# A change to a kernel

A Trainium2 kernel in raw Bass. Each change is traced through the code before it is run; then its result is given, and at the end why.

## The inputs

From the reference program:

~~~python
kernel_name = 'mk_gnn_ffn_d2_gnn_r32_024f51'
~~~

The reference program's inputs, by name, type and shape:

~~~text
x: float32 [3125, 256]
src: int32 [50000]
dst: int32 [50000]
edge_attr_32: float32 [50000, 32]
L0_gnn_We0: float32 [32, 64]
L0_gnn_be0: float32 [64]
L0_gnn_We1: float32 [32, 64]
L0_gnn_be1: float32 [64]
L0_gnn_Wo0: float32 [256]
L0_gnn_bo0: float32 []
L0_gnn_Wo1: float32 [256]
L0_gnn_bo1: float32 []
L0_gnn_Wg0: float32 [256, 256]
L0_gnn_as0: float32 [4, 64]
L0_gnn_ad0: float32 [4, 64]
L0_gnn_Wge0: float32 [64, 256]
L0_gnn_ae0: float32 [4, 64]
L0_gnn_bg0: float32 [256]
L0_gnn_Wg1: float32 [256, 256]
L0_gnn_as1: float32 [1, 256]
L0_gnn_ad1: float32 [1, 256]
L0_gnn_Wge1: float32 [64, 256]
L0_gnn_ae1: float32 [1, 256]
L0_gnn_bg1: float32 [256]
L0_ffn_gate_w: float32 [256, 8]
L0_ffn_gate_b: float32 [8]
L0_ffn_w1: float32 [8, 256, 1024]
L0_ffn_b1: float32 [8, 1024]
L0_ffn_w2: float32 [8, 1024, 256]
L0_ffn_b2: float32 [8, 256]
L1_gnn_lin_w: float32 [1, 256]
L1_gnn_lin_b: float32 [1]
L1_ffn_W_fx: float32 [256, 512]
L1_ffn_b_fx: float32 [512]
L1_ffn_W_x: float32 [256, 512]
L1_ffn_b_x: float32 [512]
L1_ffn_W_slice: float32 [64, 64]
L1_ffn_b_slice: float32 [64]
L1_ffn_W_q: float32 [64, 64]
L1_ffn_W_k: float32 [64, 64]
L1_ffn_W_v: float32 [64, 64]
L1_ffn_W_out: float32 [512, 256]
L1_ffn_b_out: float32 [256]
L1_ffn_temperature: float32 [1, 8, 1, 1]
~~~

## The kernel

This version passes the check below. Parts that the changes do not touch are left out, as marked.

~~~python
from contextlib import ExitStack
import concourse.bass as bass
from concourse import mybir
P = 128
N, E, D = 3125, 50000, 256
NB = -(-N // P)
NP = NB * P
# ... lines 8 to 14 stand in the diff
ROW = 260
BIG = 1.0e30
LN_EPS = 1e-5
SLOPE = 0.2
NE, CAP, SLOTS, FF = 8, -(-5 * N // (4 * 8)), 512, 1024
HOPS = 5
SH, SD, SG = 8, 64, 64
ALU = mybir.AluOpType
ACT = mybir.ActivationFunctionType
AX = mybir.AxisListType.X
F32, I32, F16, BF16 = mybir.dt.float32, mybir.dt.int32, mybir.dt.float16, mybir.dt.bfloat16
def after(count):
    return count + 1
class Linked:
    def __init__(self, eng, sem, base=0):
        self.eng, self.sem, self.base, self.n = eng, sem, base, 0
    def __call__(self, instruction):
        self.n += 1
        instruction.then_inc(self.sem, 1)
        self.eng.wait_ge(self.sem, after(self.base + self.n))
class Space:
    def __init__(self, nc, ctx, tag):
        self.nc, self.ctx, self.tag, self.sems, self.from_zero = nc, ctx, tag, [], []
        ctx.callback(self.close)
    def close(self):
        self.nc.clear_and_free_semaphores(self.sems + self.from_zero)
    def block(self):
        self.arm()
        self.nc.all_engine_barrier()
        return self.nc.Block()
    def arm(self):
        for sem in self.sems:
            self.nc.gpsimd.sem_inc(sem, 1)
    def sb(self, name, shape, dt=F32):
        return self.ctx.enter_context(self.nc.sbuf_tensor(f"{self.tag}_{name}", shape, dt))
    def ps(self, name, shape=(P, 512), dt=F32):
        return self.ctx.enter_context(self.nc.psum_tensor(f"{self.tag}_{name}", list(shape), dt))
    def sem(self, name):
        self.sems.append(self.nc.alloc_semaphore(f"{self.tag}_{name}"))
        return self.sems[-1]
    def pool_sem(self, name):
        self.from_zero.append(self.nc.alloc_semaphore(f"{self.tag}_{name}"))
        return self.from_zero[-1]
def at(ap, i):
    s = ap[:, bass.ds(i, 1)] if len(ap.shape) == 2 else ap[:, bass.ds(i, 1), :]
    return s if len(ap.shape) == 2 else s.rearrange("p a f -> p (a f)")
def across(row, width):
    return row.rearrange("(a n) -> a n", a=1).to_broadcast([P, width])
def constants(nc, g):
    with ExitStack() as ctx:
        s = Space(nc, ctx, "cst")
        zero = s.sb("zero", [P, 2048])
        made, filled = s.sem("made"), s.sem("filled")
# ... lines 68 to 95 left out
def graph_tables(nc, g, io):
    with ExitStack() as ctx:
        s = Space(nc, ctx, "grf")
        GRP = 8
        dst_i = s.sb("dst_i", [P, ET], I32)
        digit = s.sb("digit", [P, ET], I32)
# ... lines 102 to 109 left out
        loaded, linked, hot, used = s.sem("loaded"), s.sem("linked"), s.sem("hot"), s.sem("used")
        counted, summed, table, rooted = s.sem("counted"), s.sem("summed"), s.sem("table"), s.sem("rooted")
        have = s.sem("have")
        with s.block() as block:
            @block.sync
            def _(sp):
                sp.dma_start(dst_i[:, :], io["dst_cols"]).then_inc(loaded, 16)
                sp.dma_start(g.src_i[:, :], io["src_cols"]).then_inc(loaded, 16)
            @block.vector
            def _(dve):
# ... lines 120 to 129 left out
                with dve.Fori(0, ET // GRP) as i:
                    dve.wait_ge(used, after(i))
                    nc.vector.tensor_tensor(
                        oh_low[:, bass.ds((i % 2) * GRP, GRP), :], count16[:, :].unsqueeze(1).to_broadcast([P, GRP, P]),
                        low[:, bass.ds(i * GRP, GRP)].unsqueeze(2).to_broadcast([P, GRP, P]), ALU.is_equal)
                    nc.vector.tensor_tensor(
                        oh_high[:, bass.ds((i % 2) * GRP, GRP), :],
                        count16[:, 0:NB].unsqueeze(1).to_broadcast([P, GRP, NB]),
                        high[:, bass.ds(i * GRP, GRP)].unsqueeze(2).to_broadcast([P, GRP, NB]),
                        ALU.is_equal).then_inc(hot, 1)
# ... lines 140 to 171 left out
            def _(pe):
                pe.wait_ge(hot, after(1))
                nc.tensor.matmul(hist[:, 0:NB], zero16[:, :], oh_high[:, 0, :], start=True, stop=False,
                                 skip_group_check=True)
                with pe.Fori(0, ET // GRP) as i:
                    pe.wait_ge(hot, after(i + 1))
# ... lines 178 to 187 left out
def inverse_root(dve, link, out, var, root, half):
    link(dve.reciprocal(out, root))
    link(dve.tensor_tensor(half, out, out, ALU.mult))
    link(dve.tensor_tensor(half, half, var, ALU.mult))
    link(dve.tensor_scalar(half, half, -0.5, 1.5, ALU.mult, ALU.add))
    link(dve.tensor_tensor(out, out, half, ALU.mult))
class Norm:
    def __init__(self, s):
        self.stats, self.pair = s.sb("stats", [P, NB, 6]), s.sb("pair", [P, NB, 2])
        self.mean, self.var = s.sb("mean", [P, NB]), s.sb("var", [P, NB])
        self.root, self.half, self.rstd = (s.sb(n, [P, NB]) for n in ("root", "half", "rstd"))
        self.varied, self.rooted = s.sem("varied"), s.sem("rooted")
    def on_vector(self, dve, sem, x):
        with dve.Fori(0, NB) as b:
# ... lines 202 to 211 left out
        inverse_root(dve, link, self.rstd[:, :], self.var[:, :], self.root[:, :], self.half[:, :])
# ... lines 213 to 217 left out
def pairs(eng, body):
    with eng.Fori(0, NB // 2) as j:
# ... lines 220 to 222 left out
def project_nodes(nc, g, io, layer, x_in, normalise):
# ... lines 224 to 226 left out
    with ExitStack() as ctx:
# ... lines 228 to 248 left out
        with s.block() as block:
            @block.sync
            def _(sp):
# ... lines 252 to 257 left out
                def body(blocks):
                    if normalise:
                        for b, i, j in blocks:
                            sp.wait_ge(fed[i], after(j + 1))
                            sp.dma_start(g.x_norm[bass.ds(b * P, P), :], xs[i][:, :]).then_inc(kept[i], 16)
                    for b, i, j in blocks:
                        sp.wait_ge(m_read[i], after(j + 1))
                        sp.dma_start(g.hx_rows[bass.ds(b * P, P), :], full[i][:, :]).then_inc(stored[i], 16)
# ... lines 266 to 269 left out
                for i, turns in ((0, -(-NB // 2)), (1, NB // 2)):
                    sp.wait_ge(stored[i], after(16 * turns))
                    if normalise:
                        sp.wait_ge(kept[i], after(16 * turns))
# ... lines 274 to 339 left out
def edge_terms(s, g, io, banks):
    COLS = 8
    WIDE = COLS * P // 2
    HT = sum(HEADS)
# ... lines 344 to 346 left out
        return room[0:rows, used[0] - width:used[0]]
    ea = part(2 * COLS * P, ED).rearrange("f (i c) -> f i c", i=2)
    we, be = part(2 * PH, ED), part(1)
    wge, ae, v = part(D), part(D), part(HT)
    hid = [part(WIDE) for i in range(2)]
    terms = part(HT * ET).rearrange("p (h j) -> p h j", h=HT)
    up, down = banks[0:2], banks[2]
    wts, linked, ready, out_done = (s.sem(n) for n in ("e_wts", "e_linked", "e_ready", "e_out_done"))
    came = [s.sem(f"e_came{i}") for i in range(2)]
    upped, activated, downed, copied = (s.sem(n) for n in ("upped", "activated", "downed", "copied"))
    turns = ET // COLS
    def on_sync(sp):
        for n in range(2):
            lo, hi = n * PH, (n + 1) * PH
            sp.dma_start(we[:, lo:hi], io[f"L0_gnn_We{n}"]).then_inc(wts, 16)
            sp.dma_start(be[lo:hi, :], io[f"L0_gnn_be{n}"].rearrange("(p a) -> p a", a=1)).then_inc(wts, 16)
            sp.dma_start(wge[lo:hi, :], io[f"L0_gnn_Wge{n}"]).then_inc(wts, 16)
            sp.dma_start(ae[lo:hi, :], io[f"L0_gnn_ae{n}"].rearrange("h f -> (h f)").rearrange(
                "(a n) -> a n", a=1).to_broadcast([PH, D])).then_inc(wts, 16)
        def load(j, i):
            sp.dma_start(ea[:, i, :], io["edge_attr"][:, bass.ds(j * COLS, COLS), :].rearrange(
                "f j p -> f (j p)")).then_inc(came[i], 16)
        load(0, 0)
        load(1, 1)
        with sp.Fori(0, turns // 2 - 1) as j:
            sp.wait_ge(upped, after(4 * j + 2))
            load(2 * j + 2, 0)
            sp.wait_ge(upped, after(4 * j + 4))
            load(2 * j + 3, 1)
        sp.wait_ge(upped, after(2 * (turns - 2)))
        load(turns - 1, 0)
        sp.wait_ge(copied, after(turns))
        sp.dma_start(g.edge_terms, terms[:, :, :]).then_inc(out_done, 16)
        sp.wait_ge(out_done, after(16))
    def on_vector(dve):
        link = Linked(dve, linked)
        dve.wait_ge(wts, after(16 * 8))
        link(dve.memset(v[:, :], 0.0))
        link(dve.tensor_tensor(wge[:, :], wge[:, :], ae[:, :], ALU.mult))
        for n, lo in ((0, 0), (1, HEADS[0])):
            link(dve.tensor_reduce(v[n * PH:(n + 1) * PH, lo:lo + HEADS[n]],
                                   wge[n * PH:(n + 1) * PH, :].rearrange("p (h f) -> p h f", h=HEADS[n]),
                                   AX, ALU.add))
        dve.sem_inc(ready, 1)
        with dve.Fori(0, turns) as j:
            dve.wait_ge(downed, after(2 * j + 2))
            dve.tensor_copy(terms[:, :, bass.ds(j * COLS, COLS)],
                            down[:, 0:COLS * HT].rearrange("p (c h) -> p h c", h=HT)).then_inc(copied, 1)
    def on_scalar(act):
        with act.Fori(0, turns) as j:
            for i in range(2):
                act.wait_ge(upped, after(2 * j + i + 1))
                act.wait_ge(downed, after(2 * j + i))
# ... lines 400 to 423 stand in the diff
    return on_sync, on_vector, on_scalar, on_tensor, over
def gather_small(s, g, io):
    half = RING // 2
    ring = s.sb("ring", [P, RING, SW])
    ids = g.ids
    now = [s.sb(f"now{i}", [P, half], I32) for i in range(2)]
    came = [s.pool_sem(f"came{k}") for k in range(RING)]
    listed = s.pool_sem("listed")
    picked, taken, gate = (s.sem(n) for n in ("picked", "taken", "gate"))
    def on_pool(pool):
        def issue(j, i):
            pool.tensor_copy(now[i][:, :], ids[:, bass.ds(j * RING + i * half, half)]).then_inc(picked, 1)
            pool.wait_ge(picked, after(2 * j + i + 1))
            pool.sem_inc(gate, 1)
            for k in range(half):
                pool.indirect_dma_start(
                    out=ring[:, i * half + k, :], out_offset=None, in_=g.small,
                    in_offset=bass.IndirectOffsetOnAxis(ap=now[i][:, k:k + 1], axis=0)
                ).then_inc(came[i * half + k], 16)
        def take(j, i):
            for k in range(half):
                pool.wait_ge(came[i * half + k], 16 * (j + 1))
            pool.tensor_copy(g.per_edge[:, bass.ds(j * RING + i * half, half), :],
                             ring[:, i * half:(i + 1) * half, :]).then_inc(taken, 1)
            pool.wait_ge(taken, after(2 * j + i + 1))
        pool.dma_start(ids[:, :], io["src_rows"]).then_inc(listed, 16)
        pool.wait_ge(listed, 16)
        issue(0, 0)
        issue(0, 1)
        with pool.Fori(1, ET // RING) as j:
            for i in range(2):
                take(j - 1, i)
                issue(j, i)
        take(ET // RING - 1, 0)
        take(ET // RING - 1, 1)
    return on_pool
def counts_and_gather(nc, g, io, c_sems, blocks, first_part):
    lo, hi = blocks
    with ExitStack() as ctx:
        s = Space(nc, ctx, f"cnt{lo}")
        BANK = 512
        banks = [(c, min(BANK, NP - c)) for c in range(0, NP, BANK)]
        n_act = (len(banks) + 1) // 2
        n_dve = len(banks) // 2
        DEPTH = 3
        HALF = NP // 2
        src_f = s.sb("src_f", [P, ET])
        number = s.sb("number", [P, NP], F16)
        oh_src = s.sb("oh_src", [P, DEPTH, NP], F16)
        oh_dst = s.sb("oh_dst", [P, DEPTH, P], F16)
        count16 = s.sb("count16", [P, P], F16)
        zero16 = s.sb("zero16", [P, P], F16)
        acc = [s.ps(f"acc{i}") for i in range(len(banks))]
        numbered, linked, ready, diag = (s.sem(n) for n in ("numbered", "linked", "ready", "diag"))
        hot, used, summed, act_read, dve_read = c_sems
        gather_on_pool = gather_small(s, g, io)
        edges = edge_terms(s, g, io, acc) if first_part else None
        with s.block() as block:
# ... lines 482 to 490 left out
            def bounds(eng, b):
                return (eng.value_load(g.tiles[0:1, bass.ds(b, 1)], min_val=0, max_val=ET - 1),
                        eng.value_load(g.tiles[0:1, bass.ds(b + 1, 1)], min_val=0, max_val=ET - 1))
            @block.vector
            def _(dve):
# ... lines 496 to 500 left out
                link(dve.tensor_scalar(src_f[:, :], g.src_i[:, :], float(-HALF), None, ALU.add))
# ... lines 502 to 506 left out
                def step(t, b):
# ... lines 508 to 510 left out
                    dve.tensor_scalar(at(oh_src, (t + b) % DEPTH), number[:, :], at(src_f, t), None,
                                      ALU.is_equal).then_inc(hot, 1)
                def block_sums(b, more):
                    first, last = bounds(dve, b)
                    with dve.If(last > first):
                        with dve.Fori(first + 1, last + 1) as t:
# ... lines 517 to 520 left out
                    for n, (c, width) in enumerate(banks):
                        if n % 2:
                            dve.tensor_copy(g.counts[:, bass.ds(b, 1), c:c + width].rearrange("p a f -> p (a f)"),
                                            acc[n][:, 0:width]).then_inc(dve_read, 1)
                step(bounds(dve, lo)[0], lo)
                with dve.Fori(lo, hi - 1) as b:
# ... lines 527 to 534 left out
            def _(act):
# ... lines 536 to 539 left out
                with act.Fori(lo, hi) as b:
                    act.wait_ge(summed, after(b + 1))
                    for n, (c, width) in enumerate(banks):
                        if n % 2 == 0:
                            act.activation(g.counts[:, bass.ds(b, 1), c:c + width].rearrange("p a f -> p (a f)"),
                                           acc[n][:, 0:width], ACT.Copy).then_inc(act_read, 1)
            @block.tensor
            def _(pe):
# ... lines 548 to 551 left out
                with pe.Fori(lo, hi) as b:
                    first, last = bounds(pe, b)
# ... lines 554 to 560 left out
                    with pe.Fori(first, last + 1) as t:
                        pe.wait_ge(hot, after(t + b + 1))
                        for n, (c, width) in enumerate(banks):
                            mm = pe.matmul(acc[n][:, 0:width], at(oh_dst, (t + b) % DEPTH),
                                           oh_src[:, bass.ds((t + b) % DEPTH, 1), c:c + width].rearrange("p a f -> p (a f)"),
# ... lines 566 to 571 left out
def edge_weights(nc, g, io, layer):
# ... lines 573 to 575 left out
    with ExitStack() as ctx:
# ... lines 577 to 579 left out
        dsts = s.sb("dsts", [P, 2 * ET], I32)
        before, here, tail = dsts[:, 0:ET], dsts[:, ET:], dsts[:, :].bitcast(F32)
# ... lines 582 to 601 left out
        with s.block() as block:
# ... lines 603 to 618 left out
            def _(pool):
                pool.wait_ge(stored, after(16))
                for b in range(NB):
                    pool.indirect_dma_start(
                        out=ends[:, b, :], out_offset=None, in_=g.edge_scan,
                        in_offset=bass.IndirectOffsetOnAxis(ap=g.seg_end[:, b:b + 1], axis=0)).then_inc(gathered, 16)
                pool.wait_ge(node_done, after(1))
                for b in range(NB):
                    pool.indirect_dma_start(
                        out=g.edge_fill, out_offset=bass.IndirectOffsetOnAxis(ap=g.seg_start[:, b:b + 1], axis=0),
                        in_=fill[:, b, :], in_offset=None, bounds_check=EP - 1, oob_is_err=False).then_inc(scattered, 16)
# ... lines 630 to 681 left out
                link(dve.tensor_tensor(top[:, :, :], top[:, :, :], self_v[:, :, :], ALU.max))
                link(dve.tensor_tensor(top[:, :, :], top[:, :, :], g.node_d[:, :, 0:H], ALU.add))
                link(dve.scalar_tensor_tensor(fill[:, :, H:2 * H], top[:, :, :], SLOPE, top[:, :, :], ALU.mult, ALU.max))
                link(dve.tensor_copy(fill[:, :, 0:H], g.node_d[:, :, 0:H]))
                dve.sem_inc(node_done, 1)
                link(dve.tensor_tensor(self_v[:, :, :], self_v[:, :, :], g.node_d[:, :, 0:H], ALU.add))
                link(dve.scalar_tensor_tensor(self_v[:, :, :], self_v[:, :, :], SLOPE, self_v[:, :, :], ALU.mult, ALU.max))
                link(dve.tensor_tensor(self_v[:, :, :], self_v[:, :, :], fill[:, :, H:2 * H], ALU.subtract))
                dve.sem_inc(weighed, 1)
                dve.wait_ge(spread, after(16))
                for c in range(2 * H):
                    scan_sum(uh[:, 0, :], pe_all[:, :, c], 0.0)
                    link(dve.tensor_copy(rows[:, 0, c:c + 1], uh[:, 0, ET - 1:ET]))
                carries(2 * H, 2 * H)
                for c in range(2 * H):
                    scan_sum(pe_all[:, :, c], pe_all[:, :, c], carry[:, 0, c:c + 1])
                link(dve.tensor_tensor(uh, vh, pe_all[:, :, 0:H].rearrange("p j h -> p h j"), ALU.add))
                link(dve.scalar_tensor_tensor(u[:, :], u[:, :], SLOPE, u[:, :], ALU.mult, ALU.max))
                link(dve.tensor_tensor(uh, uh, pe_all[:, :, H:2 * H].rearrange("p j h -> p h j"), ALU.subtract))
                dve.sem_inc(weighed, 1)
                for i, (c, n) in enumerate(chunks):
                    for h in range(H):
                        k = i * H + h
                        dve.wait_ge(turned_cols, after(k + 1))
                        dve.tensor_copy(g.w_cols[:, c:c + n, h], cols_ps[k % 2][:, 0:n]).then_inc(copied_cols, 1)
            @block.scalar
            def _(act):
                act.wait_ge(weighed, after(1))
                act.activation(g.w_self[:, :, 0:H], self_v[:, :, :], ACT.Exp).then_inc(exp_done, 1)
                act.wait_ge(weighed, after(2))
                act.activation(v[:, :].rearrange("p (j h) -> p h j", h=H), uh, ACT.Exp).then_inc(exp_done, 1)
            @block.tensor
            def _(pe):
                for n in range(2):
                    pe.wait_ge(summed_up, after(n + 1))
                    for k in range(4):
                        mm = pe.transpose(turn_ps[0:2 * H, k * P:(k + 1) * P], rows[:, k, :], g.ident[:, :])
                    mm.then_inc(transposed, 1)
                    pe.wait_ge(chained, after(n + 1))
                    for k in range(2):
                        mm = pe.transpose(back_ps[:, k * 2 * H:(k + 1) * 2 * H], chain[:, k, 0:P],
                                          g.ident[0:2 * H, 0:2 * H])
                    mm.then_inc(returned, 1)
                for i, (c, n) in enumerate(chunks):
                    pe.wait_ge(w_loaded[i], after(16))
                    for h in range(H):
                        k = i * H + h
                        if k >= 2:
                            pe.wait_ge(copied_cols, after(k - 1))
                        pe.transpose(cols_ps[k % 2][:, 0:n], by_tile[i][:, h:P * H:H],
                                     g.ident[0:n, 0:n]).then_inc(turned_cols, 1)
def aggregate(nc, g, io, layer, out_dram):
# ... lines 734 to 744 stand in the diff
        y, inv = s.sb("y", [P, R]), s.sb("inv", [P, H])
        bias = s.sb("bias", [P, D])
        zero = s.sb("zero", [P, P])
        acc = s.ps("acc", (P, 2, 512))
        yh = y[:, :].rearrange("p (h f) -> p h f", h=H)
        came = [s.pool_sem(f"came{k}") for k in range(RING)]
        picked, gate, in_order, freed, summed, read, loaded, finished, stored, consts, linked = (
            s.sem(n) for n in ("picked", "gate", "in_order", "freed", "summed", "read", "loaded", "finished", "stored",
                               "consts", "linked"))
        hot, used = ([s.sem(f"{n}{k}") for k in range(2)] for n in ("hot", "used"))
        residuals = [g.x_norm] if layer == 0 else [g.x_mid, g.x_norm, io["x"]]
        n_loads = 1 + len(residuals)
        n_links = 4 + len(residuals) + (layer == 0)
        def bounds(eng, b):
            return (eng.value_load(g.tile_pairs[0:1, bass.ds(b, 1)], min_val=0, max_val=ET // 2 - 1),
                    eng.value_load(g.tile_pairs[0:1, bass.ds(b + 1, 1)], min_val=0, max_val=ET // 2 - 1))
# ... lines 761 to 777 stand in the diff
                    for k in range(RING):
                        act.wait_ge(came[k], 16 * (j + 1))
                        act.sem_inc(in_order, 1)
            @block.sync
            def _(sp):
                sp.dma_start(bias[:, :], across(io[f"L0_gnn_bg{layer}"], D)).then_inc(consts, 16)
                with sp.Fori(0, NB) as b:
                    sp.wait_ge(finished, after(b))
                    sp.dma_start(own[:, :], g.hx_rows[bass.ds(b * P, P), :]).then_inc(loaded, 16)
                    for n, src in enumerate(residuals):
                        sp.dma_start(res[:, n, :], src[bass.ds(b * P, P), :]).then_inc(loaded, 16)
                    sp.wait_ge(finished, after(b + 1))
                    sp.dma_start(out_dram[bass.ds(b * P, P), :], y[:, 0:D]).then_inc(stored, 16)
                sp.wait_ge(stored, after(16 * NB))
# ... lines 792 to 798 stand in the diff
                    for k in range(2):
                        tile = 2 * p + k
                        dve.wait_ge(in_order, after(tile + 1))
                        dve.wait_ge(used[k], after(p + b))
                        row = ring[:, bass.ds(tile % RING, 1), 0:R].rearrange("p a (h f) -> p (a h) f", h=H)
                        weighted = dve.tensor_tensor(
                            msg[:, bass.ds((p + b) % 2 * 2 + k, 1), :].rearrange("p a (h f) -> p (a h) f", h=H), row,
                            g.w_cols[:, bass.ds(tile, 1), 0:H].rearrange("p a h -> p (a h)").unsqueeze(2)
                            .to_broadcast([P, H, F + 1]), ALU.mult)
                        if frees and k:
                            weighted.then_inc(freed, 1)
                        dve.wait_ge(used[k], after(p + b + 1))
                        dve.tensor_scalar(oh[k][:, :], g.count[:, :], at(g.dst_f, tile), at(g.minus_base, b),
                                          ALU.subtract, ALU.is_equal).then_inc(hot[k], 1)
                def sum_block(b, more):
                    first, last = bounds(dve, b)
                    with dve.If(last > first):
                        dve.sem_inc(freed, 1)
                        with dve.If(last > first + 1):
                            with dve.Fori(first + 1, last) as p:
                                step(p, b, frees=True)
                        step(last, b)
                    if more:
                        step(last, b + 1)
                    link = Linked(dve, linked, 1 + n_links * b)
                    dve.wait_ge(loaded, after(16 * n_loads * (b + 1)))
                    base = res[:, 0, :]
                    link(dve.tensor_tensor(base, base, bias[:, :], ALU.add))
                    for n in range(1, len(residuals)):
                        link(dve.tensor_tensor(base, base, res[:, n, :], ALU.add))
                    dve.wait_ge(summed, after(b + 1))
                    dve.wait_ge(stored, after(16 * b))
                    for h in range(H):
                        cols = slice(h * (F + 1), (h + 1) * (F + 1))
                        looped = dve.scalar_tensor_tensor(
                            yh[:, h, :], own[:, cols], g.w_self[:, bass.ds(b, 1), h:h + 1].rearrange("p a f -> p (a f)"),
                            acc[:, bass.ds(b % 2, 1), cols].rearrange("p a f -> p (a f)"), ALU.mult, ALU.add)
                    link(looped)
                    dve.sem_inc(read, 1)
                    link(dve.reciprocal(inv[:, :], yh[:, :, F]))
                    link(dve.tensor_tensor(own[:, 0:D].rearrange("p (h f) -> p h f", h=H), yh[:, :, 0:F],
                                           inv[:, :].unsqueeze(2).to_broadcast([P, H, F]), ALU.mult))
                    link(dve.tensor_tensor(y[:, 0:D], own[:, 0:D], base, ALU.add))
                    if layer == 0:
                        link(dve.tensor_scalar(y[:, 0:D], y[:, 0:D], 0.0, None, ALU.max))
                    dve.sem_inc(finished, 1)
                step(0, 0)
                with dve.Fori(0, NB - 1) as b:
                    sum_block(b, True)
                sum_block(NB - 1, False)
            @block.tensor
            def _(pe):
                for k in range(2):
                    pe.sem_inc(used[k], 1)
                pe.wait_ge(linked, after(1))
                with pe.Fori(0, NB) as b:
                    first, last = bounds(pe, b)
                    pe.wait_ge(read, after(b))
                    sums = at(acc, b % 2)
                    pe.matmul(sums[:, 0:1], zero[:, :], zero[:, 0:1], start=True, stop=False, skip_group_check=True)
                    with pe.Fori(first, last + 1) as p:
                        for k in range(2):
                            pe.wait_ge(hot[k], after(p + b + 1))
                            pe.matmul(sums[:, 0:R], oh[k][:, :], at(msg, (p + b) % 2 * 2 + k), start=False, stop=False,
                                      skip_group_check=True).then_inc(used[k], 1)
                    pe.matmul(sums[:, 0:1], zero[:, :], zero[:, 0:1], start=False, stop=True,
                              skip_group_check=True).then_inc(summed, 1)
def route(nc, g, io):
    with ExitStack() as ctx:
        s = Space(nc, ctx, "rte")
        x = s.sb("x", [P, NB, D])
        gw, gb = s.sb("gw", [P, 2, NE]), s.sb("gb", [P, NE])
        xs = [s.sb(f"xs{i}", [P, D]) for i in range(2)]
        xt = [s.sb(f"xt{i}", [P, 2, P]) for i in range(2)]
        cube = lambda n: s.sb(n, [P, NB, NE])
        logits, hot, number, work, before = (cube(n) for n in ("logits", "hot", "number", "work", "before"))
# ... lines 875 to 887 left out
        with s.block() as block:
# ... lines 889 to 894 left out
            def _(pool):
# ... lines 896 to 898 left out
                for b in range(NB):
                    pool.indirect_dma_start(
                        out=g.expert_in, out_offset=bass.IndirectOffsetOnAxis(ap=g.slot_in[:, b:b + 1], axis=0),
                        in_=x[:, b, :], in_offset=None, bounds_check=NE * SLOTS - 1, oob_is_err=False).then_inc(sent, 16)
                pool.wait_ge(sent, 16 * NB)
            @block.vector
            def _(dve):
# ... lines 906 to 924 left out
                link(dve.tensor_tensor(hot[:, :, :], logits[:, :, :], wide(top), ALU.is_lt))
                link(dve.scalar_tensor_tensor(hot[:, :, :], hot[:, :, :], float(NE), number[:, :, :], ALU.mult, ALU.add))
                link(dve.tensor_reduce(choice[:, :], hot[:, :, :], AX, ALU.min))
                link(dve.tensor_tensor(hot[:, :, :], number[:, :, :], wide(choice), ALU.is_equal))
# ... lines 929 to 940 left out
                link(dve.tensor_tensor(before[:, :, :], before[:, :, :], hot[:, :, :], ALU.mult))
# ... lines 942 to 969 left out
            def _(pe):
# ... lines 971 to 987 left out
                pe.matmul(sums[:, 0:W], g.tri_upto[:, :], flat(hot), start=True, stop=True)
                pe.matmul(sums[:, 256:256 + W], g.ones[:, :], flat(hot), start=True, stop=True).then_inc(cumulated, 1)
def experts(nc, g, io):
    KF = FF // P
    Q = SLOTS // P
    with ExitStack() as ctx:
# ... lines 994 to 999 left out
        hid = [s.sb(f"hid{i}", [P, SLOTS]) for i in range(2)]
        y = s.sb("y", [P, Q, D])
        up = [s.ps(f"up{i}") for i in range(2)]
        turned = [s.ps(f"turned{i}") for i in range(2)]
        down = [s.ps(f"down{q}") for q in range(Q)]
# ... lines 1005 to 1014 left out
        one = lambda ap, e: ap[bass.ds(e, 1)].rearrange("a p k f -> (a p) k f")
        def by_parity(eng, body):
            with eng.Fori(0, NE // 2) as j:
                body(2 * j, 0, j)
                body(2 * j + 1, 1, j)
        with s.block() as block:
            @block.sync
            def _(sp):
                sp.dma_start(b1[:, :, :], io["L0_ffn_b1"].rearrange("e (p c) -> p e c", p=P)).then_inc(b_in, 16)
                sp.wait_ge(b_in, after(16))
                def body(e, i, j):
# ... lines 1026 to 1032 left out
                    sp.dma_start(b2[:, :], b2_d[bass.ds(e, 1), :].to_broadcast([P, D])).then_inc(b_in, 16)
                by_parity(sp, body)
            @block.gpsimd
            def _(pool):
                with pool.Fori(0, NE) as e:
# ... lines 1038 to 1042 left out
            def _(dve):
                with dve.Fori(0, NE) as e:
                    dve.wait_ge(b_in, after(16 * (e + 2)))
                    dve.wait_ge(y_left, after(e))
                    for q in range(Q):
                        dve.wait_ge(d_chunk, after(KF * (e + 1)))
                        dve.tensor_tensor(y[:, q, :], down[q][:, 0:D], b2[:, :], ALU.add).then_inc(d_read, 1)
            @block.scalar
            def _(act):
                act.wait_ge(b_in, after(16))
                with act.Fori(0, NE) as e:
# ... lines 1054 to 1057 left out
                    for c in range(KF):
# ... lines 1059 to 1063 left out
                        act.activation(hid[c % 2][:, :], up[c % 2][:, :], ACT.Relu,
                                       bias=b1[:, bass.ds(e, 1), c:c + 1].rearrange("p a f -> p (a f)")).then_inc(act_done, 1)
            @block.tensor
            def _(pe):
                pe.sem_inc(u_done, KF)
                def body(e, i, j):
# ... lines 1070 to 1074 left out
                    def first(c):
                        pe.wait_ge(act_done, after(KF * e + c - 1 if c >= 2 else KF * e))
                        for k in range(2):
                            mm = pe.matmul(up[c % 2][:, :], w1[i][:, k, c:FF:KF], xt[:, k, :], start=(k == 0), stop=(k == 1))
# ... lines 1079 to 1081 left out
                    first(0)
                    for c in range(KF):
                        if c + 1 < KF:
                            first(c + 1)
# ... lines 1086 to 1089 left out
                        for q in range(Q):
                            mm = pe.matmul(down[q][:, 0:D], hid[c % 2][:, q * P:(q + 1) * P], w2[:, c, :],
# ... lines 1092 to 1094 left out
def combine(nc, g, io):
    PART = 5
    parts = NB // PART
    MAX32 = 3.4028234663852886e38
    with ExitStack() as ctx:
# ... lines 1100 to 1104 left out
        came_by = [s.pool_sem(f"came{c}") for c in range(parts)]
        view = lambda d, c: d.rearrange("(b p) d -> p b d", p=P)[:, c * PART:(c + 1) * PART, :]
        with s.block() as block:
# ... lines 1108 to 1122 left out
            def _(pool):
                for c in range(parts):
                    if c >= 2:
                        pool.wait_ge(done, after(c - 1))
                    for b in range(PART):
                        col = c * PART + b
                        pool.indirect_dma_start(
                            out=y[c % 2][:, b, :], out_offset=None, in_=g.expert_out,
                            in_offset=bass.IndirectOffsetOnAxis(ap=g.slot_out[:, col:col + 1], axis=0)
                        ).then_inc(came_by[c], 16)
            @block.vector
            def _(dve):
# ... lines 1135 to 1138 left out
                for c in range(parts):
# ... lines 1140 to 1146 left out
                    link(dve.copy_predicated(flat(zc), flat(mask).bitcast(I32), flat(yc)))
                    for n, (limit, op) in enumerate(((MAX32, ALU.is_gt), (-MAX32, ALU.is_lt))):
                        link(dve.tensor_scalar(mask[:, :, :], yc[:, :, :], limit, None, op))
                        for b in range(PART):
                            link(dve.copy_predicated(zc[:, b, :], mask[:, b, :].bitcast(I32), edge[:, n, :]))
# ... lines 1152 to 1154 left out
class Gate:
    def __init__(self, s):
# ... lines 1157 to 1159 left out
        self.dot, self.gate = s.sb("dot", [P, 2]), s.sb("gate", [P, 2])
# ... lines 1161 to 1167 left out
    def on_vector(self, dve, link, i, turn, dis, acc_out, acc_in):
# ... lines 1169 to 1178 left out
        dve.wait_ge(self.gated[i], after(turn + 1))
        link(dve.scalar_tensor_tensor(acc_out, self.h[:, :], self.gate[:, i:i + 1], acc_in, ALU.mult, ALU.add))
        dve.sem_inc(self.added[i], 1)
    def on_scalar(self, act, i, turn):
        act.wait_ge(self.dotted[i], after(turn + 1))
        act.activation(self.gate[:, i:i + 1], self.dot[:, i:i + 1], ACT.Sigmoid,
                       bias=self.bias[:, 0:1]).then_inc(self.gated[i], 1)
TURNS = (-(-NB // 2), NB // 2)
def hop_parts(g, parity, b):
    return g.hop_parts[bass.ds(parity * NP + b * P, P), :]
def hops_start(nc, g, io):
    with ExitStack() as ctx:
# ... lines 1191 to 1193 left out
        norm, gate = Norm(s), Gate(s)
        loaded, bn = s.sem("loaded"), s.sem("bn")
        kept, saved = ([s.sem(f"{n}{i}") for i in range(2)] for n in ("kept", "saved"))
        with s.block() as block:
            @block.sync
            def _(sp):
                sp.dma_start(x[:, :, :], g.x_moe.rearrange("(b p) d -> p b d", p=P)).then_inc(loaded, 16)
                gate.load(sp, io)
                def body(blocks):
                    for b, i, j in blocks:
                        sp.wait_ge(gate.split[i], after(j + 1))
                        sp.dma_start(hop_parts(g, 0, b), gate.parts[i][:, :, :].rearrange("p n d -> p (n d)")
                                     ).then_inc(kept[i], 16)
                        sp.wait_ge(gate.added[i], after(j + 1))
                        sp.dma_start(g.x_gcn[bass.ds(b * P, P), :], acc[i][:, :]).then_inc(saved[i], 16)
# ... lines 1209 to 1213 left out
            def _(dve):
                dve.wait_ge(loaded, after(16))
                norm.on_vector(dve, bn, x)
                dve.wait_ge(gate.given, after(32))
                def body(blocks):
                    for b, i, j in blocks:
                        link = Linked(dve, gate.linked, (Gate.LINKS + 1) * b)
                        dve.wait_ge(kept[i], after(16 * j))
                        dve.wait_ge(saved[i], after(16 * j))
                        link(norm.block(dve, gate.h[:, :], x, b))
                        gate.on_vector(dve, link, i, j, at(g.dis, b), acc[i][:, :], at(x, b))
                pairs(dve, body)
            @block.scalar
            def _(act):
                norm.on_scalar(act)
                act.wait_ge(gate.given, after(32))
                pairs(act, lambda blocks: [gate.on_scalar(act, i, j) for b, i, j in blocks])
def hops(nc, g, io):
    CHUNK = 5
    with ExitStack() as ctx:
# ... lines 1234 to 1236 left out
        gate = Gate(s)
        wide, narrow = ([s.ps(f"{n}{i}") for i in range(2)] for n in ("wide", "narrow"))
        here, passed = [s.sem(f"here{c}") for c in range(NB // CHUNK)], s.sem("passed")
        kept, saved, came, summed, read = ([s.sem(f"{n}{i}") for i in range(2)] for n in (
            "kept", "saved", "came", "summed", "read"))
        with s.block() as block:
            @block.sync
            def _(sp):
                gate.load(sp, io)
                with sp.Fori(0, HOPS) as k:
# ... lines 1247 to 1251 left out
                    for c in range(NB // CHUNK):
                        sp.dma_start(hs[:, c * CHUNK:(c + 1) * CHUNK, :],
                                     g.hop_parts[bass.ds((k % 2) * NP + c * CHUNK * P, CHUNK * P), :].rearrange(
                                         "(b p) d -> p b d", p=P)).then_inc(here[c], 16)
                    def body(blocks):
                        for b, i, j in blocks:
                            turn = k * TURNS[i] + j
                            sp.wait_ge(saved[i], after(16 * turn))
                            sp.dma_start(acc[i][:, :], g.x_gcn[bass.ds(b * P, P), :]).then_inc(came[i], 16)
                        for b, i, j in blocks:
                            turn = k * TURNS[i] + j
                            sp.wait_ge(gate.split[i], after(turn + 1))
                            sp.dma_start(hop_parts(g, (k + 1) % 2, b),
                                         gate.parts[i][:, :, :].rearrange("p n d -> p (n d)")).then_inc(kept[i], 16)
                            sp.wait_ge(gate.added[i], after(turn + 1))
                            sp.dma_start(g.x_gcn[bass.ds(b * P, P), :], acc[i][:, :]).then_inc(saved[i], 16)
# ... lines 1268 to 1272 left out
            def _(dve):
                dve.wait_ge(gate.given, after(32))
                with dve.Fori(0, HOPS) as k:
                    def body(blocks):
                        for b, i, j in blocks:
                            turn = k * TURNS[i] + j
                            link = Linked(dve, gate.linked, (Gate.LINKS + 3) * (k * NB + b))
                            dis = at(g.dis, b)
                            dve.wait_ge(summed[i], after(turn + 1))
                            link(dve.tensor_scalar(gate.h[:, :], narrow[i][:, 0:D], dis, None, ALU.mult))
                            for n in (1, 0):
                                link(dve.scalar_tensor_tensor(gate.h[:, :], wide[i][:, n * D:(n + 1) * D], dis,
                                                              gate.h[:, :], ALU.mult, ALU.add))
                            dve.sem_inc(read[i], 1)
                            dve.wait_ge(kept[i], after(16 * turn))
                            dve.wait_ge(came[i], after(16 * (turn + 1)))
                            gate.on_vector(dve, link, i, turn, dis, acc[i][:, :], acc[i][:, :])
                    pairs(dve, body)
            @block.scalar
            def _(act):
                act.wait_ge(gate.given, after(32))
                with act.Fori(0, HOPS) as k:
                    pairs(act, lambda blocks: [gate.on_scalar(act, i, k * TURNS[i] + j) for b, i, j in blocks])
            @block.tensor
            def _(pe):
                with pe.Fori(0, HOPS) as k:
                    def body(blocks):
                        for b, i, j in blocks:
                            pe.wait_ge(read[i], after(k * TURNS[i] + j))
                            for t in range(NB):
                                if t % CHUNK == 0:
                                    pe.wait_ge(here[t // CHUNK], after(16 * (k + 1)))
                                count = g.counts[:, t, bass.ds(b * P, P)]
# ... lines 1306 to 1310 left out
def slice_weights(nc, g, a, io):
    HW = SH * SD
    with ExitStack() as ctx:
# ... lines 1314 to 1318 left out
        turn = [s.ps(f"turn{k}") for k in range(2)]
        both = [s.ps(f"both{o}") for o in range(2)]
        bias_ps = s.ps("bias_ps")
        loaded, linked, turned, copied, ready, folded = (
            s.sem(n) for n in ("loaded", "linked", "turned", "copied", "ready", "folded"))
        nm = lambda n: io[f"L1_ffn_{n}"]
        with s.block() as block:
# ... lines 1326 to 1340 left out
            def _(dve):
# ... lines 1342 to 1350 left out
                for k in range(2):
                    link(dve.tensor_copy(wxt[:, k, :, :].rearrange("p m n -> p (m n)"), turn[k][:, :]))
                dve.sem_inc(copied, 1)
# ... lines 1354 to 1366 left out
            def _(pe):
                pe.wait_ge(loaded, after(16 * 7))
                for k in range(2):
                    for m in range(4):
                        mm = pe.transpose(turn[k][:, m * P:(m + 1) * P], wx[:, k, m * P:(m + 1) * P], g.ident[:, :])
# ... lines 1372 to 1375 left out
                pe.wait_ge(copied, after(1))
                for o in range(2):
                    half = slice(o * SD, (o + 1) * SD)
                    for k in range(2):
                        for m in range(4):
                            c = (k * 4 + m) * SG
                            mm = pe.matmul(both[o][:, c:c + SG], wxt[half, k, m, :], wsl[half, :], start=True, stop=True)
# ... lines 1383 to 1588 left out
def slice_output(nc, g, a, io, out):
    with ExitStack() as ctx:
        s = Space(nc, ctx, "out")
        now = [s.sb(f"now{i}", [P, SH * SG]) for i in range(2)]
# ... lines 1593 to 1596 left out
        copied, done, made, stored = ([s.sem(f"{n}{i}") for i in range(2)] for n in ("copied", "done", "made", "stored"))
        with s.block() as block:
            @block.sync
            def _(sp):
                sp.dma_start(bias[:, :], across(io["L1_ffn_b_out"], D)).then_inc(loaded, 16)
                def body(blocks):
                    for b, i, j in blocks:
                        sp.wait_ge(made[i], after(j + 1))
                        sp.dma_start(out[bass.ds(b * P, P), :], y[i][:, :]).then_inc(stored[i], 16)
# ... lines 1606 to 1609 left out
            def _(act):
                def body(blocks):
                    for b, i, j in blocks:
                        act.wait_ge(done[i], after(j))
                        act.activation(now[i][:, :], at(a.swt, b), ACT.Copy).then_inc(copied[i], 1)
                pairs(act, body)
            @block.tensor
            def _(pe):
                def body(blocks):
                    for b, i, j in blocks:
                        pe.wait_ge(copied[i], after(j + 1))
                        pe.wait_ge(made[i], after(j))
                        for m in range(4):
                            mm = pe.matmul(acc[i][:, 0:D], now[i][:, m * P:(m + 1) * P], a.v2[:, m, :], start=(m == 0),
# ... lines 1624 to 1637 left out
def main_program(nc, io, out):
    with ExitStack() as whole:
# ... lines 1640 to 1643 left out
        g.hx_rows, g.small = dram("hx_rows", [NP, ROW]), dram("small", [NP, SW])
# ... lines 1645 to 1651 left out
        g.slot_in, g.slot_out = g.sb("slot_in", [P, NB], I32), g.sb("slot_out", [P, NB], I32)
        constants(nc, g)
        with ExitStack() as counted:
            g.counts = counted.enter_context(nc.sbuf_tensor("counts", [P, NB, NP], F16))
            with ExitStack() as graph:
                sb = lambda n, shape, dt=F32: graph.enter_context(nc.sbuf_tensor(n, shape, dt))
                g.src_i, g.dst_f = sb("src_i", [P, ET], I32), sb("dst_f", [P, ET])
                g.indeg, g.inv_deg, g.has, g.minus_base = (sb(n, [P, NB]) for n in ("indeg", "inv_deg", "has", "minus_base"))
                g.seg_start, g.seg_end = sb("seg_start", [P, NB], I32), sb("seg_end", [P, NB], I32)
                g.tiles, g.tile_pairs = sb("tiles", [P, NB + 1], I32), sb("tile_pairs", [P, NB + 1], I32)
# ... lines 1662 to 1665 left out
                c_sems = [c_space.sem(n) for n in ("hot", "used", "summed", "act_read", "dve_read")]
                c_space.arm()
                for layer, target in enumerate((g.x_mid, g.x_gnn)):
                    if layer:
                        project_nodes(nc, g, io, layer, g.x_mid, False)
                    with ExitStack() as held:
                        room = held.enter_context(nc.sbuf_tensor(f"room{layer}", [P, max(ET * (SW + 1), ET * SW + 2 * NB * SW, RING * ROW)], F32))
                        g.per_edge = room[:, 0:ET * SW].rearrange("p (j c) -> p j c", c=SW)
                        g.ids = room[:, ET * SW:ET * (SW + 1)].bitcast(I32)
                        g.spare = room[:, ET * SW:ET * SW + 2 * NB * SW].rearrange("p (n b c) -> p n b c", n=2, c=SW)
                        g.ring = room[:, 0:RING * ROW].rearrange("p (k c) -> p k c", c=ROW)
                        counts_and_gather(nc, g, io, c_sems, ((0, SPLIT), (SPLIT, NB))[layer], layer == 0)
# ... lines 1678 to 1694 left out
def kernel(**inputs):
# ... lines 1696 to 1700 left out
    x, src, dst, ea = a.pop("x"), a.pop("src"), a.pop("dst"), a.pop("edge_attr_32")
    src, dst, ea = pad(src, EP, NP - 1), pad(dst, EP, NP - 1), pad(ea, EP)
    arrays = {
# ... lines 1704 to 1707 left out
        "edge_attr": ea.reshape(P, ET, ED).transpose(2, 1, 0),
# ... lines 1709 to 1718 left out
~~~

## The check

Each version is built for the chip and then run in the instruction-level simulator with its race detector on. The run must end, and the outputs must be finite and agree with the reference within bounds. A version can fail by a data race, a semaphore race, a deadlock, NaN or inf, wrong values, a read of memory that it has not written, or a refusal by the build. The simulator fills memory that was never written with NaN and refuses most reads of bytes that still belong to an earlier tile.

## Change 1, to the kernel above

~~~diff
--- before.py
+++ after.py
@@ -8,7 +8,7 @@
 RING = 14
 ET = -(-(-(-E // P)) // RING) * RING
 EP = ET * P
-SPLIT = 4
+SPLIT = 6
 ED, PH = 32, 64
 HEADS = (4, 1)
 SW = 8
@@ -400,24 +400,33 @@
                 act.activation(hid[i], up[i][:, :], ACT.Relu, bias=be[:, 0:1]).then_inc(activated, 1)
     def on_tensor(pe):
         pe.wait_ge(ready, after(1))
+        def hidden(j, i, nth, k, first=False):
+            if k == 0:
+                pe.wait_ge(came[i], after(16 * nth))
+            if not first:
+                pe.wait_ge(activated, after(2 * j - 1 + k))
+            pe.matmul(up[k][:, :], we[:, :], ea[:, i, k * WIDE:(k + 1) * WIDE], start=True,
+                      stop=True).then_inc(upped, 1)
+        def outcome(j, k):
+            if k == 0:
+                pe.wait_ge(copied, after(j))
+            pe.wait_ge(activated, after(2 * j + k + 1))
+            for c in range(COLS // 2):
+                col = (k * (COLS // 2) + c) * HT
+                mm = pe.matmul(down[:, col:col + HT], hid[k][:, c * P:(c + 1) * P], v[:, :],
+                               start=True, stop=True)
+            mm.then_inc(downed, 1)
         def turn(j, i, nth):
-            pe.wait_ge(came[i], after(16 * nth))
-            pe.wait_ge(activated, after(2 * j))
             for k in range(2):
-                pe.matmul(up[k][:, :], we[:, :], ea[:, i, k * WIDE:(k + 1) * WIDE], start=True,
-                          stop=True).then_inc(upped, 1)
-            pe.wait_ge(copied, after(j))
-            for k in range(2):
-                pe.wait_ge(activated, after(2 * j + k + 1))
-                for c in range(COLS // 2):
-                    col = (k * (COLS // 2) + c) * HT
-                    mm = pe.matmul(down[:, col:col + HT], hid[k][:, c * P:(c + 1) * P], v[:, :],
-                                   start=True, stop=True)
-                mm.then_inc(downed, 1)
+                outcome(j - 1, k)
+                hidden(j, i, nth, k)
+        for k in range(2):
+            hidden(0, 0, 1, k, first=True)
         with pe.Fori(0, turns // 2) as j:
-            turn(2 * j, 0, j + 1)
             turn(2 * j + 1, 1, j + 1)
-        turn(turns - 1, 0, turns // 2 + 1)
+            turn(2 * j + 2, 0, j + 2)
+        for k in range(2):
+            outcome(turns - 1, k)
         pe.wait_ge(copied, after(turns))
     def over(eng):
         eng.wait_ge(out_done, after(16))
@@ -734,11 +743,10 @@
     H = HEADS[layer]
     F = D // H
     R = H * (F + 1)
-    half = RING // 2
     with ExitStack() as ctx:
         s = Space(nc, ctx, f"agg{layer}")
         ring = g.ring
-        now = [s.sb(f"now{i}", [P, half], I32) for i in range(2)]
+        now = [s.sb(f"now{i}", [P, RING], I32) for i in range(2)]
         oh = [s.sb(f"oh{k}", [P, P]) for k in range(2)]
         msg = s.sb("msg", [P, 4, R])
         own, res = s.sb("own", [P, ROW]), s.sb("res", [P, 3, D])
@@ -761,17 +769,19 @@
         with s.block() as block:
             @block.gpsimd
             def _(pool):
-                with pool.Fori(0, ET // RING) as j:
+                with pool.Fori(0, ET // (2 * RING)) as j:
                     for i in range(2):
-                        pool.wait_ge(freed, after(j * half + -(-(i + 1) * half // 2)))
-                        pool.tensor_copy(now[i][:, :], g.src_i[:, bass.ds(j * RING + i * half, half)]).then_inc(picked, 1)
+                        pool.tensor_copy(now[i][:, :], g.src_i[:, bass.ds((2 * j + i) * RING, RING)]).then_inc(picked, 1)
                         pool.wait_ge(picked, after(2 * j + i + 1))
                         pool.sem_inc(gate, 1)
-                        for k in range(half):
-                            pool.indirect_dma_start(
-                                out=ring[:, i * half + k, :], out_offset=None, in_=g.hx_rows,
-                                in_offset=bass.IndirectOffsetOnAxis(ap=now[i][:, k:k + 1], axis=0)
-                            ).then_inc(came[i * half + k], 16)
+                        for q in range(RING // 2):
+                            pool.wait_ge(freed, after((2 * j + i) * (RING // 2) + q + 1))
+                            pool.sem_inc(gate, 1)
+                            for k in (2 * q, 2 * q + 1):
+                                pool.indirect_dma_start(
+                                    out=ring[:, k, :], out_offset=None, in_=g.hx_rows,
+                                    in_offset=bass.IndirectOffsetOnAxis(ap=now[i][:, k:k + 1], axis=0)
+                                ).then_inc(came[k], 16)
             @block.scalar
             def _(act):
                 with act.Fori(0, ET // RING) as j:
@@ -792,7 +802,7 @@
             @block.vector
             def _(dve):
                 dve.memset(zero[:, :], 0.0).then_inc(linked, 1)
-                dve.sem_inc(freed, half)
+                dve.sem_inc(freed, RING // 2)
                 dve.sem_inc(read, 1)
                 dve.wait_ge(consts, after(16))
                 def step(p, b, frees=False):
~~~

### Trace

1. Hunks in order.
   - `SPLIT` 4 to 6: block ranges become (0,6) and (6,25).
   - `edge_terms` `on_tensor`: `hidden` and `outcome` interleave one turn apart; touches `up[0..1]`, `down`, `hid`, `ea`, and semaphores `came`, `upped`, `activated`, `downed`, `copied`.
   - `aggregate`: `half` goes; `now[i]` grows from 7 to 14 columns.
   - Pool loop: 14 trips of two whole rounds; `freed` is waited on per pair of slots, with more `gate` increments.
   - Vector: `sem_inc(freed, RING // 2)`, the same 7.

2. Constants. 50000/128 rounds up to 391, so `ET` = 392, `NB` = 25, `NP` = 3200, `turns` = 49. There are 28 ring rounds and 196 tile pairs. `ET // (2 * RING)` = 14, and 14·2·14 = 392, so no tile is dropped.

3. `SPLIT`. Does a block range cover scratch? `edge_terms` carves 2048+128+1+256+256+5+1024+1960 = 5678 fp32 columns; which buffer is `room` is left out. If it is the tail of `counts` (40000 fp32 columns, 1600 per block), it reaches blocks 21 to 24 and blocks 0 to 5 are clear. The printed counting code uses only `lo`, `hi` and running sums `t + b`, so a boundary at 6 keeps its counts. Nothing printed fails.

4. `edge_terms` coverage. The prologue does hidden(0). Trip 0 does outcome(0)/hidden(1), then outcome(1)/hidden(2). Trip 12 does outcome(24)/hidden(25), then outcome(25)/hidden(26). Trip 23 ends with outcome(47)/hidden(48), and the epilogue does outcome(48). Slot 0 is waited at nth = 1, 2, ..., 25 and slot 1 at 1, ..., 24, matching the loads.

5. Is `up[k]` overwritten early? hidden(j,k) waits `activated` for 2j-1+k, exactly activation (j-1,k). `hid[k]`: ACT waits `downed` for 2j+k, and outcome(j-1,k) is number 2j-1+k, so it is covered. `down`: outcome(j,0) waits `copied` for j. Banks 0, 1 and 2 stay separate.

6. Can this cycle? act(j,1) wants `downed` 2j+1, which is outcome(j,0). That needs act(j,0), which wants `downed` 2j. The PE queue runs outcome(j-1,0), hidden(j,0), outcome(j-1,1), hidden(j,1), outcome(j,0), so each wait has its producer earlier or on another engine that can proceed. At j = 0, act(0,1) wants `downed` 1 from outcome(0,0), which needs only act(0,0). `ea` reloads wait `upped` 4j+2, 4j+4 and 94; turn 46 ends at 2·46+2 = 94. No cycle and no early reload.

7. `now[i]`. Round r reuses the buffer of round r-2. Before it, Pool passed `freed` for 7(r-1)+7; less the initial 7, that is all pairs of rounds up to r-2. Those were freed after DVE waited `in_order`, hence after ACT waited `came`. The offset reads are finished. The two tiles grow by 56 bytes per partition in total, so a space sum is not needed.

8. `came[k]` per round: the next issue on a slot follows `freed`, which follows ACT's `wait_ge(came[k], 16 * (j + 1))`. Increments of two rounds do not mix. Progress: at pair p, DVE has freed everything below p-1 at least, while Pool needs p-7, so Pool is never starved. The last round asks for 196, that is 189 freed pairs, which DVE supplies before pair 195.

9. Ring reuse arithmetic. Round r, pair q waits `freed` for 7r+q+1. Less 7, pairs 0 to 7(r-1)+q are counted freed, and that last pair is the one overwritten. The number has no slack, so each increment must itself prove that the ring read is over.

10. What sources increment `freed`? `weighted.then_inc(freed, 1)` is attached to the read and fires on completion. The other is `dve.sem_inc(freed, 1)` in `sum_block`, a separate instruction for pair `first`. The Trainium skill's PSUM page states that an increment on a sequencer instruction waits only for dispatch of earlier engine instructions, not for their completion. What, then, precedes that `sem_inc`?

11. Blocks b ≥ 1: `step(last, b + 1)` issued the read, then `link(dve.tensor_tensor(base, base, bias...))` and later links wait for completion of later DVE instructions. ScalarE/VectorE queues are strict FIFO by the same page, so the read is over before the next `sem_inc`. These close.

12. Block 0: `step(0, 0)` runs with `frees=False`, then `sum_block` does `bounds`, `If`, `sem_inc(freed, 1)`. Inside the step, the waits are `in_order` (input arrived) and `used[k]` at after(0) = 1 and after(1) = 2. `used[k]` is armed to 1 and PE's opening `pe.sem_inc(used[k], 1)` makes it 2, so no matmul of this step is awaited. The `value_load`s read `tile_pairs`, not a completion semaphore. No wait on `hot` or `linked` stands between the `weighted` reads of slots 0 and 1 and the `sem_inc`.

13. Values: `freed` = 1 armed + 7 + 1 = 9. Pool, round 1, q = 0 waits after(7+0+1) = 9. It is met by exactly that `sem_inc`, and Pool then issues indirect DMAs writing `ring[:, 0, :]` and `ring[:, 1, :]`. DVE's reads of those slots from `step(0, 0)` are unordered with these writes. Block 0 covers about eight pairs, so `last > first` is expected to hold.

14. Did the earlier count hide this? The old first half of round 1 waited after(7+4): the initial 7 and four freed pairs, three of them after pair 0, involving `then_inc` on later DVE reads. A later completion on the FIFO engine covered pair 0. The per-pair wait removes that cover for pair 0 only. For pair 1 and on, the covering increment is on the read itself or follows a link.

15. Weighing. The edge pipeline, split, tails and buffers close. The remaining fault is the write after read on ring slots 0 and 1 at the first reuse. DVE may well finish in time physically, but no semaphore proves it, and the race detector is expected to report it. The residual doubt is whether the simulator treats the standalone increment, or the register loads before it, as following DVE's earlier reads. The forecast is a data race.

Verdict before the run: it fails with a data race (chance of passing: 27 in 100).

### Result

The version failed with a data race.

~~~text
RaceCondition: Single-core race (core 0)
WRITE(room0) without proper synchronization with prior op READ(room0) which is DVE instruction #654, but this WRITE is only synchronized with DVE instructions through #652. The current op is SDMA packets on SWDGE queue 0 (qPoolDynamic) engines 0,1,2,3,4,5,6,7,8,9,10,11,12,13,14,15 (#457 on engine 0).
Prior Instruction I-2407 : DVE TensorTensor wait:S[agg0_used0]>=1 out=[dt.float32@agg0_msg_set:[[1040, 128], [1, 260]]] in=[dt.float32@room0_set:[[3640, 128], [1, 260]], dt.float32@w_cols0_set:[[1568, 128], [1, 4], [0, 65]]] op=AluOpType.mult 
Current Instruction I-2262 :  PL DMACopy out=[dt.float32@room0_set:[[3640, 128], [1, 260]]] in=[dt.float32@hx_rows_set:[[260, 3200], [1, 260]], dt.int32@agg0_now1_set:[[14, 128], [1, 1]], R[Pool_last_index_2260]] queue=qPoolDynamic mode=Copy oob_is_err=True cce_op=AluOpType.bypass single_packet=False ant_dge_precooked=False  update:S[agg0_came0]+=16
~~~

## Trying a fix

Steps 12 and 13 found it: I-2407, DVE #654, is `step(0, 0)`'s slot 0 read; I-2262, `now1` with `came0`, is round 1's first write. A repair must complete that step before `dve.sem_inc(freed, 1)`; its last instruction already increments `hot[1]`, so waiting there suffices.

~~~diff
--- before.py
+++ after.py
@@ -854,4 +854,5 @@
                     dve.sem_inc(finished, 1)
                 step(0, 0)
+                dve.wait_ge(hot[1], after(1))
                 with dve.Fori(0, NB - 1) as b:
                     sum_block(b, True)
~~~

The armed 1 plus the last `tensor_scalar` of `step(0, 0)` make `hot[1]` 2, exactly `after(1)`. In the FIFO engine that completion covers both earlier ring reads, so the 9 in `freed` now proves them. PE only waits on `hot`, and nothing it must do precedes the wait, so no cycle arises. Later frees sit on reads or follow links. The remaining risk is a fault later in the run, which has not yet been reached. Chance of passing: 88 in 100.

The patched version passed the check.

The run confirms the cause: with one wait more, the same check passes, the rest of change 1 included, though the patched version was not run on a chip. The patch cures the fault, because the completion it awaits comes behind both reads. Only the two ring reads had to be complete before the increment, not the whole step as the try says; the wait on `hot[1]` also takes in the step's last `tensor_scalar`. The try also says that nothing PE must do precedes the wait, but `step(0, 0)` needs PE's opening `pe.sem_inc(used[k], 1)` for each `k`; PE issues both before any wait of its own in this block, so there is still no cycle. VectorE gives up one overlap, once per `aggregate` call: it waits for its first step to complete before going on. Change 1 stays whole.

## Why change 1 failed

The Trainium skill's PSUM page decides the case: an increment on a sequencer instruction follows the dispatch of earlier engine instructions, not their completion. The chip therefore has the hazard too; whether the DMA would really overtake the read is not run.

In the first kernel the wait was `after(7 + 4)` = 12. With block 0 at about eight pairs, three of the counted increments came from `then_inc` on later reads, and their completion covered the first pair.

The trace in hindsight. Step 10 decided it, by separating `dve.sem_inc(freed, 1)` from `weighted.then_inc(freed, 1)`. Steps 12 and 13 then fixed the place at block 0, round 1.

Step 3 rests on the left-out origin of `room`. Steps 13 and 14 rest on an estimate of about eight pairs in block 0 (196 / 25 = 7.84).

The result settles the doubt of step 15: the checker does not count the standalone increment as following the earlier DVE read. The message names only slot 0; slot 1 is in the same state by the code. Step 11's closing of later blocks agrees with the pass of the patched version, which adds a wait for the first step alone.

To carry over. When a change makes a buffer-release wait finer, find for each released slot the increments that the new count needs, and check that one of them is attached to the read or to a later compute instruction of the same in-order engine, or follows a wait on the completion of such an instruction or an explicit drain of that engine, the first trip included.
